# A change to a kernel

A Trainium2 kernel in Tile for eight cores. Each change is traced through the code before it is run; then its result is given, and at the end why.

## The inputs

From the reference program:

~~~python
kernel_name = 'mk_conv_preact_d1_conv_nchw64_r2_bae7de'
_drawn_inputs = setup_float32
def setup_float32(seed: int=0):
    np.random.seed(seed)
    _w = jnp.asarray
    def _rec_inputs():
        import jax
        import jax.numpy as jnp
        _gk = jax.random.key(0)
        x = -9.26e-05 + 0.9999 * jax.random.normal(jax.random.fold_in(_gk, 1), (16, 32, 96, 96), jnp.float32)
        return x
    x = _rec_inputs()
    def _L0_conv_setup():
        import jax, jax.numpy as jnp
        import numpy as np
        NUM_FEAT = 32
        N_EXPERTS = 7
        RES_SCALE = 1.0
        def _conv2d_same(x_nchw, w_oihw, b):
            y = jax.lax.conv_general_dilated(x_nchw, w_oihw, window_strides=(1, 1), padding='SAME', dimension_numbers=('NCHW', 'OIHW', 'NCHW'))
            return y + b[None, :, None, None]
        key = jax.random.key(0)
        ks = jax.random.split(key, 12)
        B, C, H, W = (16, NUM_FEAT, 96, 96)
        s = 0.05
        inp = {'x': jax.random.normal(ks[0], (B, C, H, W), jnp.float32), 'conv1_w': jax.random.normal(ks[1], (C, C, 3, 3), jnp.float32) * s, 'conv1_b': jax.random.normal(ks[2], (C,), jnp.float32) * s, 'conv2_w': jax.random.normal(ks[3], (C, C, 3, 3), jnp.float32) * s, 'conv2_b': jax.random.normal(ks[4], (C,), jnp.float32) * s, 'experts_w1': jax.random.normal(ks[5], (N_EXPERTS, C, C, 3, 3), jnp.float32) * s, 'experts_b1': jax.random.normal(ks[6], (N_EXPERTS, C), jnp.float32) * s, 'experts_w2': jax.random.normal(ks[7], (N_EXPERTS, C, C, 3, 3), jnp.float32) * s, 'experts_b2': jax.random.normal(ks[8], (N_EXPERTS, C), jnp.float32) * s, 'gate_w': jax.random.normal(ks[9], (N_EXPERTS, C), jnp.float32) * (1.0 / np.sqrt(C)), 'gate_b': jax.random.normal(ks[10], (N_EXPERTS,), jnp.float32) * 0.01}
        return inp
    _L0_conv_all = _L0_conv_setup()
    _L0_conv_in = {k: v for k, v in _L0_conv_all.items() if k in ('conv1_w', 'conv1_b', 'conv2_w', 'conv2_b', 'experts_w1', 'experts_b1', 'experts_w2', 'experts_b2', 'gate_w', 'gate_b')}
    del _L0_conv_all
    return {'x': x, 'L0_conv_conv1_w': _L0_conv_in['conv1_w'], 'L0_conv_conv1_b': _L0_conv_in['conv1_b'], 'L0_conv_conv2_w': _L0_conv_in['conv2_w'], 'L0_conv_conv2_b': _L0_conv_in['conv2_b'], 'L0_conv_experts_w1': _L0_conv_in['experts_w1'], 'L0_conv_experts_b1': _L0_conv_in['experts_b1'], 'L0_conv_experts_w2': _L0_conv_in['experts_w2'], 'L0_conv_experts_b2': _L0_conv_in['experts_b2'], 'L0_conv_gate_w': _L0_conv_in['gate_w'], 'L0_conv_gate_b': _L0_conv_in['gate_b']}
def setup_float32(seed=0):
    import zlib
    import numpy as np
    out = dict(_drawn_inputs(seed))
    spreads = {}
    factors = {'L0_conv_conv1_b': 3.598,
     'L0_conv_experts_b1': 8.0,
     'L0_conv_experts_b2': 5.905,
     'L0_conv_gate_w': 64.0,
     'L0_conv_gate_b': 36.976}
    for name, (base, spread) in spreads.items():
        noise = np.random.default_rng([zlib.crc32(name.encode()), seed]).standard_normal(out[name].shape)
        drawn = base * np.exp(spread * noise) if base else spread * noise
        out[name] = jnp.asarray(drawn.astype(out[name].dtype))
    for name, factor in factors.items():
        out[name] = (out[name] * factor).astype(out[name].dtype)
    return out
def setup_inputs():
    return {k: jnp.asarray(v).astype(jnp.bfloat16) for k, v in setup_float32(0).items()}
~~~

## The kernel

This version passes the check below.

~~~python
import numpy as np
from concourse import mybir
from concourse.libnrt import PhysicalAddress, get_dma_mask_from_physical, logical_to_physical_core_id
F32 = mybir.dt.float32
BF = mybir.dt.bfloat16
ACT = mybir.ActivationFunctionType
ALU = mybir.AluOpType
ET = mybir.EngineType
C, H, W = 32, 96, 96
HW = H * W
CHUNKS = ([4] * 6, [4] * 6)
FRAC = 1536 / 9216
NBN = 3
UNITS = {(0, k): [[0], [1], [2], [3]] for k in range(6)}
UNITS.update({(1, k): [[0], [1], [2, 3]] if k == 0 else [[0, 1], [2, 3]] for k in range(6)})
WP, C0 = 100, 2
T0 = 2
def input_shard_spec():
    return {"x": (("core_a", "core_b", "hbm"), None, None, None)}
def kernel(tc, ins, outs):
    nc = tc.nc
    x, out = ins["x"], outs[0]
    p = lambda k: ins["L0_conv_" + k]
    pp = np.arange(128)
    sel_np = (pp[:, None] // 4 == pp[None, :] % 32).astype(np.float32) * FRAC
    mk_np = np.zeros((128, 24), np.float32)
    for q in range(128):
        mk_np[q, q // 32] = 1.0
        mk_np[q, 8 + 4 + q // 32] = 1.0
        if q < 8:
            mk_np[q, 16 + q] = 1.0
    diag_np = (pp[:, None] % 32 == np.arange(32)[None, :]).astype(np.float32)
    ind_np = (pp[:, None] % 4 == np.arange(4)[None, :]).astype(np.float32) / FRAC
    consts_dram = nc.inline_tensor(np.concatenate([sel_np, mk_np, diag_np, ind_np], axis=1).astype(np.float32), name="selconst")
    import contextlib
    with contextlib.ExitStack() as es:
        cp = es.enter_context(tc.sbuf_pool(name="cp", bufs=1))
        ps1p = es.enter_context(tc.psum_pool(name="ps1p", bufs=4))
        ps2p = es.enter_context(tc.psum_pool(name="ps2p", bufs=2))
        psm = es.enter_context(tc.psum_pool(name="psm", bufs=1))
        order = [(s, k) for s in range(2) for k in range(len(CHUNKS[s]))]
        slots = {}
        for s, k in order:
            slots[s, k] = cp.tile([128, 8, CHUNKS[s][k] * W], BF, name=f"slot{s}_{k}")
        units = [(s, k, u) for s, k in order for u in UNITS.get((s, k), [[0, 1, 2, 3]])]
        cc = es.enter_context(
            tc.collective(
                replica_groups=[list(range(8))], shared_outs=[slots[o][:] for o in order], sems=len(units)
            )
        )
        manual = contextlib.ExitStack()
        manual.enter_context(tc.manual_schedule())
        F = [cp.tile([128, 24 * W], BF, name=f"F{s}") for s in range(2)]
        X4 = [cp.tile([128, 51, WP], BF, name=f"X4_{s}") for s in range(2)]
        Y4 = [cp.tile([128, 51, W], BF, name=f"Y4_{s}") for s in range(2)]
        def chunk_view(dram, s, k):
            r = CHUNKS[s][k]
            row0 = 4 * sum(CHUNKS[s][:k])
            return dram[:, row0 : row0 + 4 * r, :].rearrange("c (i r) w -> i c (r w)", i=4)
        def foff(s, k):
            return sum(CHUNKS[s][:k]) * W
        def load_F(s, a, b, eng):
            eng.dma_start(out=F[s][:, a:b], in_=x[s].rearrange("c (q h) w -> c q (h w)", q=4)[:, :, a:b])
        def load_X(s, lo, hi, eng):
            v = x[s].rearrange("c (t j) w -> j c t w", j=2)
            for j in range(2):
                eng.dma_start(
                    out=X4[s][32 * j : 32 * j + 32, lo + T0 : hi + T0, C0 : C0 + W], in_=v[j, :, lo:hi, :]
                )
        def zero_pads(s):
            nc.vector.memset(X4[s][:, :, C0 - 1 : C0 + W + 1 : W + 1], 0.0)
            nc.vector.memset(X4[s][0:64, 0:2, C0 : C0 + W], 0.0)
            nc.vector.memset(X4[s][0:64, 50:51, C0 : C0 + W], 0.0)
            nc.vector.memset(X4[s][64:128, 0:1, C0 : C0 + W], 0.0)
            nc.vector.memset(X4[s][64:128, 49:51, C0 : C0 + W], 0.0)
        wraw = [cp.tile([128, 2, 288], BF, name=f"wraw{ci}") for ci in (1, 2)]
        we = [p(f"experts_w{ci}").rearrange("e o i h w -> (e o) (i h w)") for ci in (1, 2)]
        wb = [p(f"conv{ci}_w").rearrange("o i h w -> o (i h w)") for ci in (1, 2)]
        gb = cp.tile([128, 7], BF, name="gb")
        cst = cp.tile([128, 188], F32, name="cst")
        sel = cst[:, 0:128]
        diag = cst[:, 152:184]
        shuf = cp.tile([128, 128], BF, name="shuf")
        bt = cp.tile([8, 2, 4, 32], BF, name="bt")
        nc.gpsimd.dma_start(out=gb[:], in_=p("gate_b")[:].rearrange("(o e) -> o e", o=1).broadcast_to([128, 7]))
        for a, b in ((0, 512), (512, 1280), (1280, 1792), (1792, 2304)):
            load_F(0, a, b, nc.sync)
        def load_wraw(ci, k, eng):
            if k == 0:
                eng.dma_start(out=wraw[ci][:, 0, :], in_=we[ci][0:128, :])
            else:
                eng.dma_start(out=wraw[ci][0:96, 1, :], in_=we[ci][128:224, :])
                eng.dma_start(out=wraw[ci][96:128, 1, :], in_=wb[ci])
        def load_bt(ci, eng):
            b = p(f"experts_b{ci + 1}").rearrange("e (u o) -> e u o", u=1)
            eng.dma_start(out=bt[0:7, ci], in_=b.broadcast_to([7, 4, 32]))
            b = p(f"conv{ci + 1}_b").rearrange("(e u o) -> e u o", e=1, u=1)
            eng.dma_start(out=bt[7:8, ci], in_=b.broadcast_to([1, 4, 32]))
        nc.gpsimd.dma_start(out=cst[:], in_=consts_dram[:])
        load_wraw(0, 0, nc.sync)
        load_wraw(0, 1, nc.sync)
        load_wraw(1, 0, nc.sync)
        load_bt(0, nc.gpsimd)
        load_wraw(1, 1, nc.gpsimd)
        load_bt(1, nc.gpsimd)
        load_X(0, 0, 10, nc.sync)
        load_X(0, 10, 18, nc.sync)
        load_X(0, 18, 34, nc.sync)
        load_X(0, 34, 48, nc.sync)
        load_F(1, 0, 1152, nc.sync)
        load_F(1, 1152, 2304, nc.sync)
        load_X(1, 0, 18, nc.sync)
        dum = cp.tile([128, 1], F32, name="dum")
        epst = cp.tile([128, 1], F32, name="epst")
        zw = cp.tile([128, 640], BF, name="zw")
        nc.vector.memset(dum[:], 1.0)
        nc.vector.memset(epst[:], 1e-5)
        nc.vector.memset(zw[:], 0.0)
        nc.scalar.activation(dum[:], dum[:], ACT.Exp)
        zero_pads(0)
        zero_pads(1)
        Dg = [cp.tile([128, 2, 32], BF, name=f"Dg{s}") for s in range(2)]
        for s in range(2):
            nc.vector.memset(Dg[s][:], 0.0)
        for s in range(2):
            nc.vector.memset(Y4[s][0:64, T0 - 1 : T0, :], 0.0)
            nc.vector.memset(Y4[s][64:128, T0 + 47 : T0 + 48, :], 0.0)
        warm_ps = ps2p.tile([128, 2, 256], F32, name="ps2")
        def warm(n):
            for _ in range(n):
                nc.tensor.matmul(warm_ps[:].rearrange("p a b -> p (a b)"), lhsT=zw[:, 512:640], rhs=zw[:, 0:512], start=True, stop=True)
        warm(10)
        nmax = cp.tile([128, 1], F32, name="nmax")
        ex = cp.tile([128, 8], F32, name="ex")
        esum = cp.tile([128, 1], F32, name="esum")
        rs = cp.tile([128, 1], F32, name="rs")
        gp = cp.tile([128, 2], F32, name="gp")
        g8 = cp.tile([128, 1], BF, name="g8")
        gjunk = cp.tile([128, 8], F32, name="gjunk")
        GRb = [cp.tile([128, 32], BF, name=f"GRb{k}") for k in range(2)]
        ST = [dict() for _ in range(2)]
        def stats_dve(s, a, b):
            if "st" not in ST[s]:
                ST[s].update(st=cp.tile([128, NBN if s == 0 else 5, 6], F32, name=f"st{s}"), ns=0)
            nc.vector.bn_stats(out=ST[s]["st"][:, ST[s]["ns"], :], in_=F[s][:, a:b])
            ST[s]["ns"] += 1
        def stats_act(s, a, b, parts=(0, 1)):
            if "ac" not in ST[s]:
                ST[s]["ac"] = cp.tile([128, 2], F32, name=f"ac{s}")
            ac = ST[s]["ac"]
            junk = cp.tile([128, b - a], BF, name=f"junk{s}{parts[0]}")
            src = F[s][:, a:b]
            sc = 1.0 / (HW * FRAC)
            if 0 in parts:
                nc.scalar.activation(junk[:], src, ACT.Copy, scale=sc, accum_out=ac[:, 0:1])
            if 1 in parts:
                nc.scalar.activation(junk[:], src, ACT.Square, scale=float(np.sqrt(sc)), accum_out=ac[:, 1:2])
        def stats_aggr(s):
            mv = cp.tile([128, 2], F32, name=f"mv{s}")
            nc.vector.bn_aggr(out=mv[:], in_=ST[s]["st"][:].rearrange("p a b -> p (a b)"))
            ST[s]["mv"] = mv
        def stats_comb(s):
            mv = ST[s]["mv"]
            nc.vector.scalar_tensor_tensor(
                out=mv[:, 1:2], in0=mv[:, 0:1], scalar=mv[:, 0:1], in1=mv[:, 1:2], op0=ALU.mult, op1=ALU.add
            )
        def stats_mm_act(s):
            sps = psm.tile([128, 512], F32, name="bps")
            nc.tensor.matmul(sps[:, 0:2], lhsT=sel, rhs=ST[s]["ac"][:], start=True, stop=False)
            ST[s]["sps"] = sps
        def stats_mm(s):
            if "sps" not in ST[s]:
                ST[s]["sps"] = psm.tile([128, 512], F32, name="bps")
            nc.tensor.matmul(ST[s]["sps"][:, 0:2], lhsT=sel, rhs=ST[s]["mv"][:], start=(s == 1), stop=True)
        def stats_var(s):
            sps = ST[s]["sps"]
            f = 0.25 / FRAC if s else 1.0
            ms = cp.tile([128, 1], F32, name=f"ms{s}")
            var = cp.tile([128, 1], F32, name=f"var{s}")
            nc.vector.tensor_scalar(
                out=var[:], in0=sps[:, 0:1], scalar1=sps[:, 0:1], scalar2=f, op0=ALU.mult, op1=ALU.mult
            )
            nc.vector.tensor_scalar(out=ms[:], in0=sps[:, 0:1], scalar1=f, scalar2=None, op0=ALU.mult)
            nc.vector.tensor_scalar(
                out=var[:], in0=sps[:, 1:2], scalar1=var[:], scalar2=0.0, op0=ALU.subtract, op1=ALU.max
            )
            ST[s].update(ms=ms, var=var, f=f)
        def stats_sqrt(s):
            var = ST[s]["var"]
            nc.scalar.activation(var[:], var[:], ACT.Sqrt, bias=epst[:], scale=ST[s]["f"])
        def stats_r(s):
            r = cp.tile([128, 1], F32, name=f"r{s}")
            nc.vector.reciprocal(r[:], ST[s]["var"][:])
            ST[s]["r"] = r
        def pad(s, which, eng):
            m = ST[s]["ms"]
            if which == "cols":
                v, z, ps = X4[s][:, :, C0 - 1 : C0 + W + 1 : W + 1], zw[:, 0:102].rearrange("p (a b) -> p a b", b=2), slice(0, 128)
            else:
                ps, t = {"top0": (slice(0, 64), 1), "top1": (slice(64, 128), 0), "bot0": (slice(0, 64), 50),
                         "bot1": (slice(64, 128), 49)}[which]
                v, z = X4[s][ps, t, C0 : C0 + W], zw[ps, 0:W]
            if eng is nc.scalar:
                nc.scalar.activation(v, z, ACT.Identity, bias=m[ps, :])
            else:
                eng.tensor_scalar(out=v, in0=z, scalar1=m[ps, :], scalar2=None, op0=ALU.add)
        def mean_split(s):
            mh = cp.tile([128, 2], BF, name=f"mh{s}")
            m = ST[s]["ms"][:, 0:1]
            nc.vector.tensor_scalar(out=mh[:, 0:1], in0=m, scalar1=-1.0, scalar2=None, op0=ALU.mult)
            nc.vector.scalar_tensor_tensor(
                out=mh[:, 1:2], in0=m, scalar=-1.0, in1=mh[:, 0:1], op0=ALU.mult, op1=ALU.subtract
            )
            ST[s]["mh"] = mh
        def copy_half(s, lo, hi, eng=nc.vector):
            (eng.copy if eng is nc.scalar else eng.tensor_copy)(
                X4[s][64:128, lo + T0 - 1 : hi + T0 - 1, C0 : C0 + W], X4[s][0:64, lo + T0 : hi + T0, C0 : C0 + W]
            )
        wps = psm.tile([128, 512], F32, name="wps")
        def mix(ci, wacc):
            wv = wraw[ci][:].rearrange("p k (i a) -> p k a i", a=9)
            wacc = wacc.rearrange("p (d j o) -> p d j o", d=3, j=2)
            for g, j in ((3, 0), (0, 1)):
                nc.tensor.matmul(
                    wacc[32 * g : 32 * g + 32, :, j, :], lhsT=zw[:, 0:32], rhs=zw[:, 0:96], start=True, stop=True
                )
            for step in range(12):
                for g in range(4):
                    steps = [(j, d, k) for j in range(2) if 0 <= g - j <= 2 for d in range(3) for k in range(2)]
                    if step >= len(steps):
                        continue
                    j, d, k = steps[step]
                    nc.tensor.matmul(
                        wacc[32 * g : 32 * g + 32, d, j, :], lhsT=wv[:, k, (g - j) * 3 + d, :], rhs=GRb[k][:],
                        start=(k == 0), stop=(k == 1),
                    )
        W1 = [cp.tile([128, 3, 2, 32], BF, name=f"W1_{s}") for s in range(2)]
        W2 = cp.tile([128, 3, 2, 32], BF, name="W2")
        W1f = cp.tile([128, 192], F32, name="W1f")
        def scale_w1(s):
            nc.vector.tensor_scalar(
                out=W1[s][:].rearrange("p a b c -> p (a b c)"), in0=W1f[:] if s else wps[:, 0:192], scalar1=ST[s]["r"][:], scalar2=None,
                op0=ALU.mult,
            )
        kb = cp.tile([128, 2], F32, name="kb")
        def kbias_mm(ci):
            nc.tensor.matmul(
                ST[0]["bps"][:, 2 + ci : 3 + ci], lhsT=bt[:, ci].rearrange("e g o -> e (g o)"), rhs=g8[0:8, :],
                start=True, stop=True, skip_group_check=True,
            )
        O = {o: slots[o][:, 0, :] for o in order}
        def bias1_mm(s):
            mh = ST[s]["mh"]
            ps = ST[s]["bps"]
            for di in range(3):
                for g in range(4):
                    nc.tensor.matmul(
                        ps[32 * g : 32 * g + 32, 0:2], lhsT=W1[s][:, di, 0, :], rhs=mh[:], start=(di == 0),
                        stop=(di == 2), skip_group_check=True,
                    )
        def bias1(s):
            b1 = cp.tile([128, 1], F32, name=f"b1_{s}")
            ps = ST[s]["bps"]
            nc.vector.tensor_scalar(
                out=b1[:], in0=ps[:, 0:1], scalar1=ps[:, 1:2], scalar2=kb[:, 0:1] if s else ps[:, 2:3], op0=ALU.add,
                op1=ALU.add,
            )
            ST[s]["b1"] = b1
        def residual_coef(s):
            r = ST[s]["r"]
            r1 = cp.tile([128, 1], F32, name=f"r1_{s}")
            nc.vector.tensor_scalar(out=r1[:], in0=r[:], scalar1=1.0, scalar2=None, op0=ALU.add)
            for j in range(2):
                q = slice(32 * j, 32 * j + 32)
                nc.vector.tensor_scalar(out=Dg[s][q, j, :], in0=diag[q, :], scalar1=r1[q, :], scalar2=None, op0=ALU.mult)
        def residual_bias(s):
            r, ms = ST[s]["r"], ST[s]["ms"]
            be = cp.tile([128, 1], F32, name=f"be_{s}")
            nc.vector.scalar_tensor_tensor(
                out=be[:], in0=ms[:, 0:1], scalar=r[:], in1=kb[:, 1:2] if s else ST[s]["bps"][:, 3:4], op0=ALU.mult, op1=ALU.subtract
            )
            nc.vector.tensor_scalar(out=be[:], in0=be[:], scalar1=-1.0, scalar2=None, op0=ALU.mult)
            ST[s]["be"] = be
        G1 = [(1, -1), (0, 0), (1, 0), (0, 1)]
        DX = [(1, slice(0, 96), slice(0, 96)), (0, slice(1, 96), slice(0, 95)), (2, slice(0, 95), slice(1, 96))]
        def conv1_mm(s, t, n):
            ps = ps1p.tile([128, 512], F32, name="ps1")
            acc = ps[:, 0 : n * W].rearrange("p (n w) -> p n w", w=W)
            for d in range(3):
                for g, (j, sh) in enumerate(G1):
                    a = t + sh + T0
                    nc.tensor.matmul(
                        acc[32 * g : 32 * g + 32], lhsT=W1[s][:, d, j, :],
                        rhs=X4[s][:, a : a + n, C0 - 1 + d : C0 - 1 + d + W],
                        start=(d == 0), stop=(d == 2), skip_group_check=True,
                    )
            return ps
        def evac1(s, ps, t, n, eng, pa=0, pb=128, skip=0):
            n -= skip
            dst = Y4[s][pa:pb, t + skip + T0 : t + skip + n + T0, :].rearrange("p n w -> p (n w)")
            src = ps[pa:pb, skip * W : (skip + n) * W]
            b1 = ST[s]["b1"][pa:pb, :]
            if eng is nc.scalar:
                nc.scalar.activation(dst, src, ACT.Relu, bias=b1)
            else:
                nc.vector.tensor_scalar(out=dst, in0=src, scalar1=b1, scalar2=0.0, op0=ALU.add, op1=ALU.max)
        def half_mm(s, t, na, nb, split=0):
            pss = [ps1p.tile([128, 512], F32, name="ps1") for _ in range(2 if split else 1)]
            for d in range(3):
                for g in range(4):
                    j, sh = G1[g % 2]
                    n = (na, nb)[g // 2]
                    a = t + (na if g >= 2 else 0) + sh + T0
                    nc.tensor.matmul(
                        pss[split * (g // 2)][32 * g : 32 * g + 32, 0 : n * W].rearrange("p (n w) -> p n w", w=W),
                        lhsT=W1[s][:, d, j, :], rhs=X4[s][:, a : a + n, C0 - 1 + d : C0 - 1 + d + W],
                        start=(d == 0), stop=(d == 2), skip_group_check=True,
                    )
            return s, t, na, nb, pss, split
        def half_evac(hp, parts=(0, 1)):
            s, t, na, nb, pss, split = hp
            for h, n, a in ((0, na, t), (1, nb, t + na)):
                if h not in parts:
                    continue
                q = slice(64 * h, 64 * h + 64)
                dst = Y4[s][0:64, a + T0 : a + T0 + n, :].rearrange("p n w -> p (n w)")
                src, b1 = pss[split * h][q, 0 : n * W], ST[s]["b1"][q, :]
                if split and h:
                    nc.vector.tensor_scalar(out=dst, in0=src, scalar1=b1, scalar2=0.0, op0=ALU.add, op1=ALU.max)
                else:
                    nc.scalar.activation(dst, src, ACT.Relu, bias=b1)
        def half_dup(hp, part=None):
            s, t, na, nb = hp[:4]
            n = na + nb
            if part is not None:
                t, n = ((t, na), (t + na, nb))[part]
            nc.vector.tensor_copy(Y4[s][64:128, t + T0 - 1 : t + T0 - 1 + n, :], Y4[s][0:64, t + T0 : t + T0 + n, :])
        def conv2_mm(s, k):
            n = CHUNKS[s][k] // 2
            tb = 2 * sum(CHUNKS[s][:k])
            pss = []
            for par, (j, sh) in enumerate([(1, -1), (0, 0)]):
                ps = ps2p.tile([128, 2, 256], F32, name="ps2")
                acc = ps[:, 0, 0 : n * W].rearrange("p (n w) -> p n w", w=W)
                for di, (d, oc, ic) in enumerate(DX):
                    for i in range(4):
                        a = tb + i * n + sh + T0
                        nc.tensor.matmul(
                            acc[32 * i : 32 * i + 32, :, oc], lhsT=W2[:, d, j, :], rhs=Y4[s][:, a : a + n, ic],
                            start=(di == 0), stop=False, skip_group_check=True,
                        )
                for i in range(4):
                    a = tb + i * n + T0
                    nc.tensor.matmul(
                        acc[32 * i : 32 * i + 32, :, :], lhsT=Dg[s][:, par, :],
                        rhs=X4[s][:, a : a + n, C0 : C0 + W], start=False, stop=True, skip_group_check=True,
                    )
                pss.append(ps)
            return pss
        def conv2_add(s, k, pss):
            n = CHUNKS[s][k] // 2
            dst = O[s, k].rearrange("p (n b w) -> p b n w", b=2, w=W)
            for par in range(2):
                src = pss[par][:, 0, 0 : n * W].rearrange("p (n w) -> p n w", w=W)
                be = ST[s]["be"]
                if par:
                    nc.scalar.activation(dst[:, par], src, ACT.Identity, bias=be[:])
                else:
                    nc.vector.tensor_scalar(out=dst[:, par], in0=src, scalar1=be[:], scalar2=None, op0=ALU.add)
        def conv2_pairs(s, k, i0, pss=None):
            n = CHUNKS[s][k] // 2
            tb = 2 * sum(CHUNKS[s][:k])
            pss = pss or [ps2p.tile([128, 2, 256], F32, name="ps2") for _ in range(2)]
            accs = [
                [pss[par][64 * par + 32 * e : 64 * par + 32 * e + 32, 0, 0 : n * W].rearrange("p (n w) -> p n w", w=W)
                 for e in range(2)] for par in range(2)
            ]
            for di, (d, oc, ic) in enumerate(DX):
                for par, (j, sh) in enumerate([(1, -1), (0, 0)]):
                    for e in range(2):
                        a = tb + (i0 + e) * n + sh + T0
                        nc.tensor.matmul(
                            accs[par][e][:, :, oc], lhsT=W2[:, d, j, :], rhs=Y4[s][:, a : a + n, ic],
                            start=(di == 0), stop=False, skip_group_check=True,
                        )
            for par in range(2):
                for e in range(2):
                    a = tb + (i0 + e) * n + T0
                    nc.tensor.matmul(
                        accs[par][e], lhsT=Dg[s][:, par, :], rhs=X4[s][:, a : a + n, C0 : C0 + W], start=False,
                        stop=True, skip_group_check=True,
                    )
            return pss
        def conv2_pairs_add(s, k, i0, pss, act=(1,)):
            n = CHUNKS[s][k] // 2
            dst = O[s, k][32 * i0 : 32 * i0 + 64].rearrange("p (n b w) -> p b n w", b=2, w=W)
            for par in range(2):
                q = slice(64 * par, 64 * par + 64)
                src = pss[par][q, 0, 0 : n * W].rearrange("p (n w) -> p n w", w=W)
                if par in act:
                    nc.scalar.activation(dst[:, par], src, ACT.Identity, bias=ST[s]["be"][q, :])
                else:
                    nc.vector.tensor_scalar(out=dst[:, par], in0=src, scalar1=ST[s]["be"][q, :], scalar2=None, op0=ALU.add)
        def make_shuf():
            nc.vector.tensor_tensor(
                out=shuf[:].rearrange("p (q m) -> p q m", q=4), in0=sel.rearrange("p (q m) -> p q m", q=4),
                in1=cst[:, 184:188].rearrange("p (q u) -> p q u", u=1).broadcast_to([128, 4, 32]), op=ALU.mult,
            )
        def shuffle(s, t, eng):
            ps = ps1p.tile([128, 512], F32, name="ps1")
            fv = F[s][:].rearrange("p (h w) -> p h w", w=W)
            nt = min(4, H // 2 - t)
            for g in range(4):
                rows = [2 * (t + e) + g for e in range(nt)]
                for q in sorted({r // 24 for r in rows if r < H}):
                    es_ = [e for e in range(nt) if rows[e] // 24 == q and rows[e] < H]
                    h0, n = rows[es_[0]] % 24, len(es_)
                    nc.tensor.matmul(
                        ps[32 * g : 32 * g + 32, es_[0] * W : (es_[0] + n) * W].rearrange("p (n w) -> p n w", w=W),
                        lhsT=shuf[:, 32 * q : 32 * q + 32], rhs=fv[:, h0 : h0 + 2 * n - 1 : 2, :],
                        start=True, stop=True, skip_group_check=True,
                    )
            last = t + nt == H // 2
            parts = [(slice(0, 64), nt), (slice(64, 128), nt - 1)] if last else [(slice(0, 128), nt)]
            for q, n in parts:
                dst = X4[s][q, t + T0 : t + T0 + n, C0 : C0 + W]
                src = ps[q, 0 : n * W].rearrange("p (n w) -> p n w", w=W)
                if eng is nc.scalar:
                    nc.scalar.activation(dst, src, ACT.Copy)
                else:
                    nc.vector.tensor_copy(dst, src)
        def gate_col(k):
            nc.vector.scalar_tensor_tensor(
                out=gjunk[:], in0=ex[:], scalar=rs[:], in1=cst[:, 128 + 8 * k : 136 + 8 * k], op0=ALU.mult,
                op1=ALU.mult, accum_out=gp[:, k : k + 1] if k < 2 else g8[:],
            )
        def gate_diag(k):
            nc.vector.tensor_scalar(out=GRb[k][:], in0=diag, scalar1=gp[:, k : k + 1], scalar2=None, op0=ALU.mult)
        stats_dve(0, 0, 512)
        stats_act(0, 512, 1280)
        stats_dve(0, 1280, 1792)
        nc.vector.tensor_reduce(out=nmax[:], in_=gb[:], axis=mybir.AxisListType.X, op=ALU.max, negate=True)
        nc.scalar.activation(ex[:, 0:7], gb[:], ACT.Exp, bias=nmax[:], accum_out=esum[:])
        nc.scalar.activation(dum[:], dum[:], ACT.Sqrt)
        stats_dve(0, 1792, 2304)
        stats_mm_act(0)
        warm(1)
        stats_aggr(0)
        nc.vector.reciprocal(rs[:], esum[:])
        nc.vector.tensor_copy(ex[:, 7:8], esum[:])
        stats_comb(0)
        stats_mm(0)
        gate_col(0)
        gate_col(1)
        gate_diag(0)
        gate_diag(1)
        warm(2)
        mix(0, wps[:, 0:192])
        copy_half(0, 0, 10, nc.gpsimd)
        stats_var(0)
        stats_sqrt(0)
        pad(0, "cols", nc.scalar)
        pad(0, "top1", nc.gpsimd)
        copy_half(0, 18, 34, nc.gpsimd)
        gate_col(2)
        ST[0]["bps"] = psm.tile([128, 512], F32, name="bps")
        mean_split(0)
        BN = (0, 256, 768, 1280, 1792, 2304)
        def bn(lo, hi):
            for b in range(lo, hi):
                stats_dve(1, BN[b], BN[b + 1])
        stats_r(0)
        pad(0, "top0", nc.vector)
        scale_w1(0)
        residual_coef(0)
        w2ps = ps1p.tile([128, 512], F32, name="ps1")
        mix(1, w2ps[:, 0:192])
        nc.scalar.activation(W2[:].rearrange("p a b c -> p (a b c)"), w2ps[:, 0:192], ACT.Copy)
        kbias_mm(0)
        bias1_mm(0)
        hA = conv1_mm(0, 0, 2)
        hB = conv1_mm(0, 2, 2)
        hm = conv1_mm(0, -1, 1)
        bias1(0)
        p4 = conv1_mm(0, 4, 2)
        kbias_mm(1)
        evac1(0, hA, 0, 2, nc.scalar)
        evac1(0, hm, -1, 1, nc.scalar, 64, 128)
        evac1(0, hB, 2, 2, nc.vector)
        evac1(0, p4, 4, 2, nc.scalar)
        copy_half(0, 10, 18)
        residual_bias(0)
        nc.vector.tensor_copy(kb[:], ST[0]["bps"][:, 2:4])
        c0a = conv2_pairs(0, 0, 0)
        p6 = conv1_mm(0, 6, 2)
        nc.scalar.activation(W1f[:], wps[:, 0:192], ACT.Copy)
        conv2_pairs_add(0, 0, 0, c0a)
        evac1(0, p6, 6, 2, nc.scalar)
        hp8 = half_mm(0, 8, 3, 2, 1)
        bn(0, 1)
        half_evac(hp8)
        make_shuf()
        c0b = conv2_pairs(0, 0, 2)
        hp13 = half_mm(0, 13, 2, 2, 1)
        half_dup(hp8)
        conv2_pairs_add(0, 0, 2, c0b, (0,))
        c1a = conv2_pairs(
            0, 1, 0, [wps[:].rearrange("p (a b) -> p a b", a=2), ps1p.tile([128, 2, 256], F32, name="ps1")]
        )
        half_evac(hp13)
        half_dup(hp13)
        hp17 = half_mm(0, 17, 4, 4, 1)
        conv2_pairs_add(0, 1, 0, c1a)
        c1b = conv2_pairs(0, 1, 2)
        half_evac(hp17)
        conv2_pairs_add(0, 1, 2, c1b, (0,))
        half_dup(hp17)
        hp25 = half_mm(0, 25, 4, 4)
        half_evac(hp25)
        copy_half(0, 34, 48)
        conv2_add(0, 2, conv2_mm(0, 2))
        pad(0, "bot0", nc.scalar)
        pad(0, "bot1", nc.scalar)
        hp33 = half_mm(0, 33, 4, 4)
        half_evac(hp33)
        bn(1, 2)
        half_dup(hp25)
        bn(2, 4)
        c3 = conv2_mm(0, 3)
        conv2_add(0, 3, c3)
        hp41 = half_mm(0, 41, 4, 3)
        half_dup(hp33)
        bn(4, 5)
        stats_aggr(1)
        stats_comb(1)
        c4 = conv2_mm(0, 4)
        stats_mm(1)
        half_evac(hp41)
        copy_half(1, 0, 10)
        stats_var(1)
        half_dup(hp41)
        stats_sqrt(1)
        mean_split(1)
        conv2_add(0, 4, c4)
        pad(1, "top0", nc.scalar)
        pad(1, "cols", nc.scalar)
        stats_r(1)
        pad(1, "top1", nc.vector)
        scale_w1(1)
        c5 = conv2_mm(0, 5)
        ST[1]["bps"] = psm.tile([128, 512], F32, name="bps")
        bias1_mm(1)
        hp = half_mm(1, 0, 5, 4, 1)
        bias1(1)
        conv2_add(0, 5, c5)
        copy_half(1, 10, 18)
        half_evac(hp)
        shuffle(1, 18, nc.scalar)
        shuffle(1, 22, nc.scalar)
        half_dup(hp, 1)
        half_dup(hp, 0)
        residual_coef(1)
        residual_bias(1)
        copy_half(1, 18, 19)
        pad(1, "bot0", nc.vector)
        pad(1, "bot1", nc.vector)
        def step(hpa, chunk, shuf_a=(), shuf_d=()):
            hp = half_mm(*hpa)
            half_evac(hp)
            ps = conv2_mm(*chunk)
            conv2_add(*chunk, ps)
            for t in shuf_a:
                shuffle(1, t, nc.scalar)
            for t in shuf_d:
                shuffle(1, t, nc.vector)
            half_dup(hp)
        step((1, 9, 4, 4), (1, 0), (26,), (30,))
        step((1, 17, 4, 4), (1, 1), (34,), (38,))
        step((1, 25, 4, 4), (1, 2), (42,), (46,))
        step((1, 33, 4, 4), (1, 3))
        step((1, 41, 4, 3), (1, 4))
        conv2_add(1, 5, conv2_mm(1, 5))
        manual.close()
        for arm in tc.SwitchCoreId([ET.Pool, ET.SP]):
            rank = arm.logical % 8
            base = arm.logical - rank
            phys = lambda rr: logical_to_physical_core_id(base + rr, arm.node_id_4)
            if rank == 0:
                inc = sum(bin(get_dma_mask_from_physical(phys(rr), phys(0))).count("1") for rr in range(1, 8))
                cc.wait_entry_barrier(synchronizes=[slots[order[0]][:, 1:8, :]])
                def own(h):
                    r = CHUNKS[0][0]
                    nc.sync.dma_start(
                        out=out[0][:, 2 * h * r : 2 * h * r + 2 * r, :].rearrange("c (i r) w -> i c (r w)", i=2),
                        in_=O[0, 0][64 * h : 64 * h + 64],
                    )
                own(0)
                for n, (s, k, il) in enumerate(units):
                    first = 1 if (s, k) == (0, 0) else 0
                    if n == 2:
                        own(1)
                    cc.wait_inc(cc.sems[n], inc, acquire=[slots[s, k][32 * il[0] : 32 * il[-1] + 32, 1:8, :]])
                    r = CHUNKS[s][k]
                    row0 = 4 * sum(CHUNKS[s][:k])
                    ov = out.rearrange("(q v) c h w -> v c q (h w)", v=2)[s]
                    for i in il:
                        f0 = (row0 + i * r) * W
                        nc.sync.dma_start(
                            out=ov[:, first:8, f0 : f0 + r * W], in_=slots[s, k][32 * i : 32 * i + 32, first:8, :]
                        )
            else:
                dst = PhysicalAddress.from_phys(phys(0) % 128)
                mask = get_dma_mask_from_physical(phys(rank), phys(0))
                for n, (s, k, il) in enumerate(units):
                    q = slice(32 * il[0], 32 * il[-1] + 32)
                    cc.remote_dma(
                        slots[s, k][q, rank, :], O[s, k][q], remote_sem=cc.sems[n], pid=dst.pnc,
                        routing_id=dst.rid, dma_engine_mask=mask,
                    )
~~~

## The check

Each version is built for the chip and then run in the instruction-level simulator with its race detector on. The run must end, and the outputs must be finite and agree with the reference within bounds. A version can fail by a data race, a semaphore race, a deadlock, NaN or inf, wrong values, a read of memory that it has not written, or a refusal by the build. The simulator fills memory that was never written with NaN and refuses most reads of bytes that still belong to an earlier tile. Tile gives a tile its slot at its first write; tiles of one tag take their slots in the order in which the code first writes them, while other ready work may be reordered; a deadlock over slots is found when the kernel is built.

## Change 1, to the kernel above

~~~diff
--- before.py
+++ after.py
@@ -141,7 +141,7 @@
         ST = [dict() for _ in range(2)]
         def stats_dve(s, a, b):
             if "st" not in ST[s]:
-                ST[s].update(st=cp.tile([128, NBN if s == 0 else 5, 6], F32, name=f"st{s}"), ns=0)
+                ST[s].update(st=cp.tile([128, NBN if s == 0 else 7, 6], F32, name=f"st{s}"), ns=0)
             nc.vector.bn_stats(out=ST[s]["st"][:, ST[s]["ns"], :], in_=F[s][:, a:b])
             ST[s]["ns"] += 1
         def stats_act(s, a, b, parts=(0, 1)):
@@ -465,7 +465,7 @@
         gate_col(2)
         ST[0]["bps"] = psm.tile([128, 512], F32, name="bps")
         mean_split(0)
-        BN = (0, 256, 768, 1280, 1792, 2304)
+        BN = (0, 256, 512, 704, 832, 1344, 1856, 2304)
         def bn(lo, hi):
             for b in range(lo, hi):
                 stats_dve(1, BN[b], BN[b + 1])
@@ -496,49 +496,51 @@
         nc.scalar.activation(W1f[:], wps[:, 0:192], ACT.Copy)
         conv2_pairs_add(0, 0, 0, c0a)
         evac1(0, p6, 6, 2, nc.scalar)
-        hp8 = half_mm(0, 8, 3, 2, 1)
+        hp8 = half_mm(0, 8, 3, 3, 1)
         bn(0, 1)
         half_evac(hp8)
         make_shuf()
         c0b = conv2_pairs(0, 0, 2)
-        hp13 = half_mm(0, 13, 2, 2, 1)
+        p13 = conv1_mm(0, 13, 4)
         half_dup(hp8)
         conv2_pairs_add(0, 0, 2, c0b, (0,))
+        bn(1, 2)
         c1a = conv2_pairs(
             0, 1, 0, [wps[:].rearrange("p (a b) -> p a b", a=2), ps1p.tile([128, 2, 256], F32, name="ps1")]
         )
-        half_evac(hp13)
-        half_dup(hp13)
+        evac1(0, p13, 13, 4, nc.scalar)
         hp17 = half_mm(0, 17, 4, 4, 1)
         conv2_pairs_add(0, 1, 0, c1a)
+        bn(2, 3)
         c1b = conv2_pairs(0, 1, 2)
         half_evac(hp17)
         conv2_pairs_add(0, 1, 2, c1b, (0,))
         half_dup(hp17)
-        hp25 = half_mm(0, 25, 4, 4)
-        half_evac(hp25)
+        p24 = conv1_mm(0, 24, 4)
+        p28 = conv1_mm(0, 28, 4)
+        evac1(0, p24, 24, 4, nc.scalar)
+        evac1(0, p28, 28, 4, nc.scalar)
         copy_half(0, 34, 48)
+        bn(3, 4)
         conv2_add(0, 2, conv2_mm(0, 2))
         pad(0, "bot0", nc.scalar)
         pad(0, "bot1", nc.scalar)
-        hp33 = half_mm(0, 33, 4, 4)
-        half_evac(hp33)
-        bn(1, 2)
-        half_dup(hp25)
-        bn(2, 4)
-        c3 = conv2_mm(0, 3)
-        conv2_add(0, 3, c3)
-        hp41 = half_mm(0, 41, 4, 3)
-        half_dup(hp33)
         bn(4, 5)
+        conv2_add(0, 3, conv2_mm(0, 3))
+        p32 = conv1_mm(0, 32, 4)
+        p36 = conv1_mm(0, 36, 4)
+        evac1(0, p32, 32, 4, nc.scalar)
+        evac1(0, p36, 36, 4, nc.scalar)
+        bn(5, 7)
         stats_aggr(1)
         stats_comb(1)
+        hp40 = half_mm(0, 40, 4, 4)
+        stats_mm(1)
         c4 = conv2_mm(0, 4)
-        stats_mm(1)
-        half_evac(hp41)
+        half_evac(hp40)
         copy_half(1, 0, 10)
         stats_var(1)
-        half_dup(hp41)
+        half_dup(hp40)
         stats_sqrt(1)
         mean_split(1)
         conv2_add(0, 4, c4)
~~~

### Trace

1. The diff, hunk by hunk.
 - `stats_dve`: tile `st1` grows from [128,5,6] to [128,7,6] F32.
 - `BN`: seven segments of `F[1]` instead of five.
 - `hp8` becomes (3,3); `hp13`, with its evac and dup, becomes `p13 = conv1_mm(0, 13, 4)` plus `evac1`. `bn(1,2)` and `bn(2,3)` are placed earlier.
 - `hp25` and `hp33`, with their dups, become `p24`, `p28`, `p32`, `p36`, each with an `evac1` on ScalarE. `bn(3,4)`, `bn(4,5)` and `bn(5,7)` are spread out.
 - `hp41` (4,3) becomes `hp40` (4,4), and `stats_mm(1)` moves ahead of `c4`.
 - Touched: `st1`, `F[1]`, `X4[0]`, `Y4[0]`, PSUM tags `ps1`, `ps2`, `bps`. No semaphore of the collective and no output DMA changes.

2. Statistics. The widths are 256, 256, 192, 128, 512, 512, 448, which sum to 2304. The largest is 512, the width already used.
 - The calls are `bn(0,1)`, `(1,2)`, `(2,3)`, `(3,4)`, `(4,5)`, `(5,7)`, so `ns` runs 0 to 6 and all seven entries of `st1` are written before `stats_aggr(1)` reads 42 elements.
 - Question: does an unequal split bias the result? The old split, 256 and four of 512, was also unequal, and each six-value record belongs to its own segment. The Trainium skill does not say how the aggregate weights records. Equal weights would shift a mean over random normal data only slightly.
 - `f = 0.25 / FRAC` acts on a normalised mean and second moment, so the segment count does not enter. `F[1]` is loaded in full by two DMAs before the first segment. `st1` grows by 48 bytes per partition.

3. Meaning of the `Y4[0]` rows. `X4` lower partitions at index t+2 hold image rows 2t and 2t+1; the upper ones hold 2t+2 and 2t+3, since `copy_half` writes at `lo + T0 - 1`. With `G1`, groups 0 and 1 give rows 2t and 2t+1 (pair t), and groups 2 and 3 give pair t+1. Thus `conv1_mm(t, n)` fills both lower t..t+n-1 and upper t..t+n-1. `half_mm` plus `half_dup` fills lower t..t+N-1 and upper t-1..t+N-2.

4. Coverage after the change.
 - Lower: hA, hB, p4, p6 give 0..7; hp8 8..13; p13 13..16; hp17 17..24; p24 24..27; p28 28..31; p32 32..35; p36 36..39; hp40 40..47.
 - Upper: hm -1; early tiles 0..7; hp8 7..12; p13 13..16; hp17 16..23; p24 to p36 24..39; hp40 39..46; the memset at `T0 + 47` gives 47.
 - Is the join at 12/13 complete without `half_dup(hp13)`? Upper 12 is pair 13, which hp8 now computes because nb became 3. Upper 13 is pair 14 from p13's groups 2 and 3. No gap. The join at 23/24 likewise closes because hp17 ends at lower 24.
 - Rows written twice (lower 13 and 24, upper 7, 16 and 39) receive the same convolution.

5. The conv2 reads of `Y4[0]` from `c0b` on, against writes earlier in the code.
 - `c0b`: t 3..7, upper 7 from p6, whose evac is earlier.
 - `c1a`: t 7..11; lower 7 from p6, lower 8..11 from `half_evac(hp8)`, upper from `half_dup(hp8)`, all earlier.
 - `c1b`: t 11..15; `evac1(0, p13, 13, 4, nc.scalar)` stands before it and supplies 13..15; upper 12 is from hp8's dup.
 - `conv2_mm(0, 2)`: t 15..23; upper 23 from `half_dup(hp17)`.
 - `conv2_mm(0, 3)`: t 23..31; upper 31 is pair 32 from p28's groups 2 and 3, so it does not need p32.
 - `c4`: t 31..39; upper 39 is from p36, so standing before `half_dup(hp40)` is harmless.
 - `c5`: t 39..47, after `half_dup(hp40)` and the memset.

6. Does any new conv1 read `X4` before it is filled? It reads indices t+1 to t+n+2.
 - p13: 14..19. Index 19 in the upper half comes from `copy_half(0, 18, 34, nc.gpsimd)`, which covers 19..34.
 - p24: 25..30. p28: 29..34, and it precedes `copy_half(0, 34, 48)`, which starts at 35. Its last index, 34, is exactly the last one the GpSimd copy wrote.
 - p32: 33..38 and p36: 37..42, after that copy.
 - hp40: 41..49; index 49 lower is loaded rows 94 and 95, upper is `pad(0, "bot1", nc.scalar)`, earlier in the code. The tile has 51 rows.
 - hp8: 9..15, inside `copy_half(0, 10, 18)` and the first copy.

7. Overlapping writes: hp8's second half is evacuated by VectorE into lower 11..13, and p13 by ScalarE writes lower 13. `half_dup(hp8)` reads lower 13 between them. `half_dup(hp17)` reads lower 24 before p24's evac rewrites it. These are ordinary tile accesses, and the framework tracks RAW, WAR and WAW across engines and emits the waits. The same holds for upper 39, read by `c4` and rewritten by `half_dup(hp40)`. No race remains.

8. Slots of `ps1` (four). Order of first writes: w2ps, hA, hB, hm, p4, p6, hp8a, hp8b, p13, c1a's tile, hp17a, hp17b, p24, p28, p32, p36, hp40.
 - p13 needs p4 released: its evac is earlier. c1a's tile needs p6: evacuated earlier.
 - hp17a and hp17b need hp8a and hp8b: `half_evac(hp8)` is earlier.
 - p24 needs p13: evacuated before hp17. p28 needs c1a's tile: `conv2_pairs_add(0, 1, 0, c1a)` is earlier.
 - p32 and p36 need hp17a and hp17b: evacuated. hp40 needs p24: evacuated.
 No tile waits for a reader later in the code, so no cycle.

9. `ps2` (two slots): `conv2_add(0, 3, conv2_mm(0, 3))` frees its pair before c4, and c4's add precedes c5. `bps` (one slot): `stats_mm(1)` needs `ST[0]["bps"]` free; the copy into `kb` and `residual_bias(0)` were its last readers, far earlier. `stats_comb(1)` on VectorE does not wait for later TensorE work, so moving `stats_mm(1)` ahead of `c4` cannot lock.

10. PSUM rules. `conv1_mm` with n=4 writes 384 fp32 columns, within the 512 of one bank. The Trainium skill's PSUM page clears written bits per bank and 32-partition quadrant. The four groups occupy different quadrants, each with its own start at d=0, so the interleaving is sound. `evac1` reads PSUM into SBUF on ScalarE with an SBUF bias, which is legal.

11. Weighing. The riskiest new access is p28's read of upper `X4` index 34 before `copy_half(0, 34, 48)`; `copy_half(0, 18, 34, nc.gpsimd)` closes it. The next is the upper 12/13 join, closed by hp8's third row. Nothing found fails; a small doubt stays on the aggregate of seven records. The forecast is a pass.

Verdict before the run: it passes the check (chance of passing: 95 in 100).

### Result

The version passed the check.

## Why change 1 passed

A near version read memory that it had not written, or went out of bounds:

~~~text
concourse.bass_interp.WorkerFailure: Worker process crashed during simulation: 1 (exit code 1), 2 (exit code 1), 3 (exit code 1), 4 (exit code 1), 5 (exit code 1), 6 (exit code 1), 7 (exit code 1), 8 (exit code 1)
Worker 1 raised RuntimeError: Attempt to read data for sbuf tensor Y4_0_127 (id: 22) accessed memory that's partially uninitialized
(The other workers' errors are in this exception's `raised`, and on stderr.)
~~~

From that version to this one:

~~~diff
--- before.py
+++ after.py
@@ -497,5 +497,5 @@
         conv2_pairs_add(0, 0, 0, c0a)
         evac1(0, p6, 6, 2, nc.scalar)
-        hp8 = half_mm(0, 8, 3, 2, 1)
+        hp8 = half_mm(0, 8, 3, 3, 1)
         bn(0, 1)
         half_evac(hp8)
@@ -517,8 +517,8 @@
         conv2_pairs_add(0, 1, 2, c1b, (0,))
         half_dup(hp17)
-        p25 = conv1_mm(0, 25, 4)
-        p29 = conv1_mm(0, 29, 4)
-        evac1(0, p25, 25, 4, nc.scalar)
-        evac1(0, p29, 29, 4, nc.scalar)
+        p24 = conv1_mm(0, 24, 4)
+        p28 = conv1_mm(0, 28, 4)
+        evac1(0, p24, 24, 4, nc.scalar)
+        evac1(0, p28, 28, 4, nc.scalar)
         copy_half(0, 34, 48)
         bn(3, 4)
@@ -528,18 +528,18 @@
         bn(4, 5)
         conv2_add(0, 3, conv2_mm(0, 3))
-        p33 = conv1_mm(0, 33, 4)
-        p37 = conv1_mm(0, 37, 4)
-        evac1(0, p33, 33, 4, nc.scalar)
-        evac1(0, p37, 37, 4, nc.scalar)
+        p32 = conv1_mm(0, 32, 4)
+        p36 = conv1_mm(0, 36, 4)
+        evac1(0, p32, 32, 4, nc.scalar)
+        evac1(0, p36, 36, 4, nc.scalar)
         bn(5, 7)
         stats_aggr(1)
         stats_comb(1)
-        hp41 = half_mm(0, 41, 4, 3)
+        hp40 = half_mm(0, 40, 4, 4)
         stats_mm(1)
         c4 = conv2_mm(0, 4)
-        half_evac(hp41)
+        half_evac(hp40)
         copy_half(1, 0, 10)
         stats_var(1)
-        half_dup(hp41)
+        half_dup(hp40)
         stats_sqrt(1)
         mean_split(1)
~~~

The easy place to break is a seam in `Y4[0]` between a tile from `half_mm` and one from `conv1_mm`. `half_dup` copies lower rows t..t+N-1 to upper rows t-1..t+N-2, so the upper half ends one row short of the lower. `conv1_mm(0, t, n)` fills both halves at t..t+n-1.

`hp8 = half_mm(0, 8, 3, 3, 1)` fills lower 8..13 and upper 7..12; `p13` continues at 13. hp17 fills upper 16..23, and `p24 = conv1_mm(0, 24, 4)` continues at 24. `p36` ends at 39; `hp40` gives upper 39..46. Every read stays covered, and overlapping rows get the same values.

The near version kept `half_mm(0, 8, 3, 2, 1)`, whose dup ends at upper 11 while `p13` starts at 13: upper 12 was never written. `p25` likewise left upper 24 missing after 23. The message names `Y4_0`, partially uninitialized, but no instruction. The first reader of row 12 in code order is `c1b = conv2_pairs(0, 1, 2)`, which reads rows 11..15 on all 128 partitions; `conv2_mm(0, 3)`, reading 23..31, would meet row 24.

The deciding rule, in the statement of the check and in the message, is that unwritten SBUF may as a rule not be read; the row arithmetic comes from the code.

On a chip. No chip run of this version is shown, and a pass in the simulator leaves that open.

The trace in hindsight. The forecast was right. Step 4 decided it by closing the 12/13 and 23/24 joins, and step 5 checked the readers from `c0b` on.

Step 11 ranks wrongly: "The riskiest new access is p28's read of upper `X4` index 34". The removed `hp25 = half_mm(0, 25, 4, 4)` already read indices up to 29+0+2+3 = 34, also before `copy_half(0, 34, 48)`, so that bound did not change. The accesses put at risk were the upper `Y4[0]` rows 12 and 24: the near version's run failed on `Y4_0`, and the row counts leave only those two rows unwritten.

Step 2's doubt over how seven unequal records are weighted is settled only to this extent: the result stayed within the check's bounds.

To carry over. When a tile whose upper half comes from a shifted copy is followed by one that fills both halves directly, list the rows written in each half and check that the copy's last upper row meets the next tile's first.
